# A change to a kernel

A Trainium2 kernel in Tile. Each change is traced through the code before it is run; then its result is given, and at the end why.

## The inputs

From the reference program:

~~~python
kernel_name = 'mk_sandwich_d1_jaxref_r8_a3af0e'
~~~

The reference program's inputs, by name, type and shape:

~~~text
L0_attn_x: float32 [1, 2048, 256]
L0_attn_Wq: float32 [256, 256]
L0_attn_Wk: float32 [256, 256]
L0_attn_Wv: float32 [256, 256]
L0_attn_Wo: float32 [256, 256]
L0_attn_conv_w: float32 [256, 1, 4]
L0_attn_conv_b: float32 [256]
L0_attn_Wig: float32 [256, 256]
L0_attn_big: float32 [256]
L0_attn_Wog: float32 [256, 256]
L0_attn_bog: float32 [256]
L0_attn_Wg: float32 [256, 16]
L0_attn_bg: float32 [16]
L0_attn_vnw: float32 [16]
L0_attn_vnb: float32 [16]
L0_attn_mnw: float32 [16]
L0_attn_mnb: float32 [16]
L0_attn_gnw: float32 [256]
L0_attn_gnb: float32 [256]
L0_attn_ln1w: float32 [256]
L0_attn_ln1b: float32 [256]
L0_attn_ln2w: float32 [256]
L0_attn_ln2b: float32 [256]
L0_attn_Wgate: float32 [256, 1024]
L0_attn_Wval: float32 [256, 1024]
L0_attn_Wout: float32 [1024, 256]
L0_ffn_router_w: float32 [8, 256]
L0_ffn_w_gate: float32 [8, 256, 176]
L0_ffn_w_up: float32 [8, 256, 176]
L0_ffn_w_down: float32 [8, 176, 256]
L0_ffn_sw_gate: float32 [256, 704]
L0_ffn_sw_up: float32 [256, 704]
L0_ffn_sw_down: float32 [704, 256]
L0_ffn_shared_gate_w: float32 [256]
~~~

## The kernel

This version passes the check below. Parts that the changes do not touch are left out, as marked.

~~~python
from contextlib import ExitStack
from itertools import cycle
import concourse.bass as bass
import concourse.tile as tile
from concourse import mybir
from concourse.masks import make_identity, make_upper_triangular
from concourse._compat import with_exitstack
F32 = mybir.dt.float32
U32 = mybir.dt.uint32
I32 = mybir.dt.int32
AF = mybir.ActivationFunctionType
ALU = mybir.AluOpType
AX = mybir.AxisListType
SP, PE = mybir.EngineType.SP, mybir.EngineType.PE
DVE, POOL = mybir.EngineType.DVE, mybir.EngineType.Pool
ACT = mybir.EngineType.Activation
P = 128
EPS = 1e-5
L2_EPS = 1e-12
TB = 256
TOPK = 2
@with_exitstack
def kernel_body(ctx: ExitStack, tc: tile.TileContext, a: dict, out: bass.AP):
# ... lines 24 to 26 left out
    T, C = x.shape
    H = a["Wg"].shape[1]
    D = C // H
    KC = C // P
    KCONV = a["conv_w"].shape[2]
    HALO = KCONV - 1
    FF = a["Wgate"].shape[1]
    NF = FF // P
    E, _, I = a["w_gate"].shape
    SI = a["sw_gate"].shape[1]
    GU = 2 * I
    WE = KC * GU + 2 * C
    NS = SI // P
    TAIL = SI - NS * P
    NT = TB // P
    NB = T // TB
    NH = NT * H
    NP = NT * TOPK
    assert T % TB == 0 and NT == 2 and KC == 2 and P < I <= 2 * P and TAIL == 64 and E == 8
    ES = T + P
    NR = T * TOPK // P + E - 1
    ROWS = E * ES + E * P
    const = ctx.enter_context(tc.tile_pool(name="const", bufs=1))
    wpool = ctx.enter_context(tc.tile_pool(name="weights", bufs=1))
    act = ctx.enter_context(tc.tile_pool(name="act", bufs=1))
    attention = ExitStack()
    att = attention.enter_context(
        tc.tile_pool(name="attention", bufs=1, side="right", reuse_waits="tile")
    )
    small = ctx.enter_context(tc.tile_pool(name="small", bufs=2))
    ps = ctx.enter_context(tc.tile_pool(name="ps", bufs=2, space=bass.MemoryType.PSUM))
    BANKS = {"A": 2, "B": 1, "M": 3, "S": 1, "D": 1}
    def psum(part):
        return ps.tile([P, 512], F32, tag=part, name=f"ps{part}", bufs=BANKS[part])
    ident = const.tile([P, P], F32, name="ident")
    make_identity(nc, ident)
    ones = const.tile([P, P], F32, name="ones")
    nc.gpsimd.memset(ones, 1.0)
    neg_half = const.tile([P, NT], F32, name="neg_half")
    nc.gpsimd.memset(neg_half, -0.5)
    earlier = const.tile([P, P], F32, name="earlier")
    make_upper_triangular(nc, earlier, diag=False)
    W = C + 2
    zeros = const.tile([P, W], F32, name="zeros")
    nc.gpsimd.memset(zeros, 0.0)
    nc.gpsimd.memset(zeros[:, C : C + 1], float(T * TOPK))
    first_pair_i = const.tile([P, NB * NT], I32, name="first_pair_i")
    nc.gpsimd.iota(first_pair_i, [[P * TOPK, NB * NT]], base=0, channel_multiplier=TOPK)
    first_pair = const.tile([P, NB * NT], F32, name="first_pair")
    count_i = const.tile([P, NR], I32, name="count_i")
    nc.gpsimd.iota(count_i, [[1, NR]], base=0, channel_multiplier=0)
    count = const.tile([P, NR], F32, name="count")
    experts_iota = count[:, 0:E]
    first_rows = const.tile([P, E], F32, name="first_rows")
    block_rows = const.tile([P, NR], F32, name="block_rows")
    xs = tc.dram_tile([ROWS, W], F32, name="xs")
    ys = tc.dram_tile([T * TOPK, C], F32, name="ys")
    def in_tokens(ap, b):
        return ap[b * TB : (b + 1) * TB, :].rearrange("(n p) c -> p n c", p=P)
    x_tiles = {}
    def load_x(b):
        x_tiles[b] = act.tile([P, NT, C], F32, tag="x", name=f"x_{b}", bufs=NB)
        nc.sync.dma_start(x_tiles[b], in_tokens(x, b))
    def in_rows(ap):
        return ap.rearrange("(k p) n -> p k n", p=P)
    first, gate_names = ("ln1w", "ln1b", "conv_b"), ("big", "bog")
    out_names = ("ln2w", "ln2b", "gnw", "gnb")
    setup = [act.tile([P, NT, C], F32, tag="h1", name=f"setup{i}", bufs=3) for i in range(3)]
    in_rows_, gate_rows = setup[0][0 : len(first), 0, :], setup[0][0 : len(gate_names), 1, :]
    bg_row, out_rows = setup[1][0:1, 0, :], setup[1][0 : len(out_names), 1, :]
    r_rows = setup[2][0 : E + 1, 0, :]
    load_x(0)
    for r, nm in enumerate(first):
        nc.scalar.dma_start(in_rows_[r : r + 1, :], a[nm].unsqueeze(0))
    conv_w = const.tile([P, KC, KCONV], F32, name="conv_w")
    nc.scalar.dma_start(conv_w, a["conv_w"].rearrange("(k p) o j -> p k (o j)", p=P))
    warm = const.tile([P, NT], F32, name="warm")
    nc.scalar.activation(warm, neg_half, AF.Silu)
    w_qk = att.tile([P, KC, 2 * C], F32, name="w_qk")
    nc.sync.dma_start(w_qk[:, :, C:], in_rows(a["Wk"]))
    w_v = att.tile([P, KC, C], F32, name="w_v")
    nc.sync.dma_start(w_v, in_rows(a["Wv"]))
    w_io = att.tile([P, KC, 2 * C], F32, name="w_io")
    nc.sync.dma_start(w_io[:, :, 0:C], in_rows(a["Wig"]))
    head_rows = {nm: const.tile([P, D], F32, name=nm) for nm in ("vnw", "vnb", "mnw", "mnb")}
    for r, nm in enumerate(gate_names):
        nc.scalar.dma_start(gate_rows[r : r + 1, :], a[nm].unsqueeze(0))
    bg_raw = const.tile([1, H], F32, name="bg_raw")
    nc.scalar.dma_start(bg_raw, a["bg"].unsqueeze(0))
    for nm in ("vnw", "vnb"):
        nc.scalar.dma_start(head_rows[nm], a[nm].partition_broadcast(P))
    load_x(1)
    w_g_raw = const.tile([P, KC, H], F32, name="w_g_raw")
    nc.sync.dma_start(w_g_raw, in_rows(a["Wg"]))
    nc.sync.dma_start(w_qk[:, :, 0:C], in_rows(a["Wq"]))
    nc.sync.dma_start(w_io[:, :, C:], in_rows(a["Wog"]))
    def load_out_rows():
        for r, nm in enumerate(out_names):
            nc.gpsimd.dma_start(out_rows[r : r + 1, :], a[nm].unsqueeze(0))
    def load_rows():
        for nm in ("mnw", "mnb"):
            nc.gpsimd.dma_start(head_rows[nm], a[nm].partition_broadcast(P))
        nc.gpsimd.dma_start(r_rows[0:E, :], a["router_w"])
        nc.gpsimd.dma_start(r_rows[E : E + 1, :], a["shared_gate_w"].unsqueeze(0))
    w_o = att.tile([P, KC, C], F32, name="w_o")
    nc.sync.dma_start(w_o, in_rows(a["Wo"]))
    load_x(2)
    w_gate = wpool.tile([P, KC, FF], F32, name="w_gate")
    nc.sync.dma_start(w_gate, in_rows(a["Wgate"]))
    w_val = wpool.tile([P, KC, FF], F32, name="w_val")
    nc.sync.dma_start(w_val, in_rows(a["Wval"]))
    w_out = wpool.tile([P, NF, C], F32, name="w_out")
    nc.sync.dma_start(w_out, in_rows(a["Wout"]))
    for b in range(3, NB):
        load_x(b)
    s_gu = wpool.tile([P, KC, (2 * NS + 1) * P], F32, name="s_gu")
# ... lines 143 to 147 left out
    ):
        nc.sync.dma_start(s_gu[:, :, c0:c1], in_rows(src))
    s_down = wpool.tile([P, NS + 1, C], F32, name="s_down")
    nc.sync.dma_start(s_down[:, 0:NS, :], in_rows(a["sw_down"][0 : NS * P, :]))
    nc.sync.dma_start(s_down[0:TAIL, NS, :], a["sw_down"][NS * P :, :])
    cols_a = const.tile([P, KC, len(first)], F32, name="cols_a")
    cols_b = const.tile([P, KC, len(gate_names) + 1], F32, name="cols_b")
    cols_c = const.tile([P, KC, len(out_names)], F32, name="cols_c")
    w_r = const.tile([P, KC, E + 1], F32, name="w_r")
    def to_columns(*groups):
        for src, dst in groups:
            n = src.shape[0]
            pt = psum("S")
            for k in range(KC):
                nc.tensor.transpose(
                    pt[:, k * 16 : k * 16 + n], src[:, k * P : (k + 1) * P], ident[:n, :n]
                )
            nc.vector.tensor_copy(
                dst, pt[:, 0 : KC * 16].rearrange("p (k n) -> p k n", k=KC)[:, :, 0:n]
            )
    (ln1w, ln1b, conv_b), (big_h, bog_h, bg_h), (ln2w, ln2b, gnw, gnb) = (
        [[cols[:, k, r : r + 1] for k in range(KC)] for r in range(cols.shape[2])]
        for cols in (cols_a, cols_b, cols_c)
    )
    w_g = att.tile([P, KC, C], F32, name="w_g")
    wv_sum = const.tile([P, KC * H], F32, name="wv_sum")
    wv_heads = w_v.rearrange("p k (h d) -> p (k h) d", d=D)
    def center_weights():
        nc.vector.tensor_reduce(wv_sum, wv_heads, AX.X, ALU.add)
        nc.vector.scalar_tensor_tensor(
            wv_heads, wv_sum.unsqueeze(2).to_broadcast([P, KC * H, D]), -1.0 / D, wv_heads,
            ALU.mult, ALU.add,
        )
    def spread_decay():
        nc.vector.tensor_copy(
            w_g.rearrange("p k (h r) -> p k h r", r=D),
            w_g_raw.unsqueeze(3).to_broadcast([P, KC, H, D]),
        )
    def vector_columns():
        to_columns((in_rows_, cols_a))
    def gate_columns():
        nc.vector.tensor_copy(
            bg_row.rearrange("o (h r) -> o h r", r=D), bg_raw.unsqueeze(2).to_broadcast([1, H, D])
        )
        to_columns((gate_rows, cols_b[:, :, 0:2]), (bg_row, cols_b[:, :, 2:]))
        nc.vector.tensor_scalar(cols_b, cols_b, 0.5, None, ALU.mult)
    def way_out_columns():
        to_columns((out_rows, cols_c))
        nc.vector.tensor_scalar(cols_c[:, :, 3:], cols_c[:, :, 3:], 0.5, None, ALU.mult)
        nc.vector.tensor_scalar(cols_c[:, :, 2:3], cols_c[:, :, 2:3], 2.0, None, ALU.mult)
    def tables_ready():
        to_columns((r_rows, w_r))
        nc.vector.tensor_copy(count, count_i)
        nc.vector.tensor_scalar(first_rows, experts_iota, float(ES), None, ALU.mult)
        nc.vector.tensor_scalar(block_rows, count, float(P), None, ALU.mult)
        nc.gpsimd.tensor_copy(first_pair, first_pair_i)
        nc.gpsimd.memset(seen, 0.0)
        nc.gpsimd.memset(s_down[TAIL:, NS, :], 0.0)
        nc.gpsimd.memset(shid[TAIL:, NS, :], 0.0)
    def rsqrt(part, y, t):
        w = small.tile(list(t.shape), F32, tag=f"rw{part}{t.shape[1]}", name="rw")
        nc.vector.tensor_scalar(
            y.bitcast(I32), t.bitcast(I32), -0.5, float(0x5F1FFFF9), ALU.mult, ALU.add
        )
        for by, less in ((-0.703952253, 1.68191391), (-0.50000016, 1.50000048)):
            nc.vector.tensor_tensor(w, y, y, ALU.mult)
            nc.vector.scalar_tensor_tensor(w, w, by, t, ALU.mult, ALU.mult)
            nc.vector.scalar_tensor_tensor(y, w, less, y, ALU.add, ALU.mult)
    def stats(part, src):
        nt = src.shape[1]
        st = small.tile([P, nt, 6], F32, tag=f"st{part}", name="ln_st")
        mv = small.tile([P, nt, 2], F32, tag=f"mv{part}", name="ln_mv", bufs=4)
        for n in range(nt):
            nc.vector.bn_stats(st[:, n, :], src[:, n, :])
            nc.vector.bn_aggr(mv[:, n, :], st[:, n, :])
        return mv
    def behind(*engines):
        traced, held = nc.cur_bb.bb.instructions, ExitStack()
        for engine in engines:
            last = next((i for i in reversed(traced) if i.engine == engine), None)
            if last is not None:
                held.enter_context(tc.issue_after(last))
        return held
    def scale_of(part, src):
        mv = stats(part, src)
        nt = src.shape[1]
        rs = small.tile([P, nt], F32, tag=f"rs{part}", name="ln_rs")
        nc.gpsimd.tensor_scalar(rs, mv[:, :, 1], EPS, None, ALU.add)
        nc.gpsimd.tensor_tensor(rs, rs, neg_half[:, 0:nt], ALU.pow)
        return mv, rs
    def normalize(part, dst, src, mv, rs):
        nt = src.shape[1]
        nb = small.tile([P, nt], F32, tag=f"nb{part}", name="ln_nb")
        nc.vector.scalar_tensor_tensor(nb, mv[:, :, 0], -1.0, rs, ALU.mult, ALU.mult)
        for n in range(nt):
            nc.scalar.activation(
                dst[:, n, :], src[:, n, :], AF.Identity, bias=nb[:, n : n + 1],
                scale=rs[:, n : n + 1],
            )
    def heads(t):
        return t.rearrange("p n (h d) -> p (n h) d", d=D)
    def per_head(s):
        return s.unsqueeze(2).to_broadcast([P, NH, D])
    def over_heads(row):
        return row.unsqueeze(1).to_broadcast([P, NH, D])
    def center(dst, src):
        total = small.tile([P, NH], F32, tag="hn_sum", name="hn_sum")
        nc.vector.tensor_reduce(total, heads(src), AX.X, ALU.add)
        nc.vector.scalar_tensor_tensor(
            heads(dst), per_head(total), -1.0 / D, heads(src), ALU.mult, ALU.add
        )
    def squares(part, t):
        sq = att.tile([P, NT, C], F32, tag=f"sq{part}", name="sq", bufs=2)
        nc.scalar.activation(sq, t, AF.Square)
        return sq
    def head_sums(dst, t):
        nc.vector.tensor_reduce(dst, heads(t), AX.X, ALU.add)
    def to_channels(part, src):
        pt = psum(part)
        for k in range(KC):
            for n in range(NT):
                nc.tensor.transpose(
                    pt[:, k * TB + n * P : k * TB + (n + 1) * P], src[:, n, k * P : (k + 1) * P],
                    ident,
                )
        return pt.rearrange("p (k t) -> p k t", k=KC)
    def product(po, lhs, rhs):
        for i in range(len(lhs)):
            nc.tensor.matmul(po, lhs[i], rhs[i], start=(i == 0), stop=(i == len(lhs) - 1))
    def tok(n):
        return slice(n * P, (n + 1) * P)
    live = [{} for _ in range(NB)]
    seen = const.tile([P, 2, E], F32, name="seen")
    shid = act.tile([P, NS + 1, TB], F32, name="shid")
    halo, last = [None], [None]
    def enter(b):
        t, xt = live[b], x_tiles[b]
        def enter_stats():
            mv = stats("L", xt)
            inner = small.tile([P, NT], F32, tag="inner", name=f"inner_{b}", bufs=3)
            va = small.tile([P, NT], F32, tag="va", name=f"va_{b}", bufs=3)
            nc.gpsimd.tensor_scalar(va, mv[:, :, 1], 1.0 + EPS, EPS * EPS, ALU.mult, ALU.add)
            nc.gpsimd.tensor_tensor(inner, va, neg_half, ALU.pow)
            t.update(mv=mv, inner=inner, va=va)
        def enter_back():
            mv, inner, va = t["mv"], t["inner"], t["va"]
            outer = small.tile([P, NT], F32, tag="outer", name=f"outer_{b}")
            nc.gpsimd.tensor_scalar(outer, mv[:, :, 1], EPS, None, ALU.add)
            nc.gpsimd.tensor_tensor(outer, outer, neg_half, ALU.pow)
            back = small.tile([P, NT], F32, tag="back", name=f"back_{b}", bufs=5)
            nc.gpsimd.tensor_tensor(back, va, inner, ALU.mult)
            nc.gpsimd.tensor_tensor(back, back, outer, ALU.mult)
            t.update(back=back)
        def enter_norm():
            ln = att.tile([P, NT, C], F32, tag="ln1", name=f"ln1_{b}", bufs=5)
            normalize("L", ln, xt, t["mv"], t["inner"])
            t.update(ln=ln)
        return enter_stats, enter_back, enter_norm
    def project(b):
        t = live[b]
        banks = cycle("AMAM" if b < 3 else "A")
        ss = {}
        def hT():
            hT_ = att.tile([P, KC, HALO + TB], F32, tag="hT", name=f"hT_{b}", bufs=3)
            if halo[0] is None:
                nc.gpsimd.memset(hT_[:, :, 0:HALO], 0.0)
            else:
                nc.gpsimd.tensor_copy(hT_[:, :, 0:HALO], halo[0][:, :, TB : TB + HALO])
            pt = to_channels(next(banks), t["ln"])
            for k in range(KC):
                nc.scalar.activation(
                    hT_[:, k, HALO:], pt[:, k, :], AF.Identity, bias=ln1b[k], scale=ln1w[k]
                )
            halo[0] = t["hT"] = hT_
        def tap0():
            t["xc"] = att.tile([P, KC, TB], F32, tag="xc", name=f"xc_{b}", bufs=2)
            for k in range(KC):
                nc.scalar.activation(
                    t["xc"][:, k, :], t["hT"][:, k, 0:TB], AF.Identity, bias=conv_b[k],
                    scale=conv_w[:, k, 0:1],
                )
        def tap(k, j):
            def run():
                xc = t["xc"][:, k, :]
                nc.vector.scalar_tensor_tensor(
                    xc, t["hT"][:, k, j : j + TB], conv_w[:, k, j : j + 1], xc, ALU.mult, ALU.add
                )
            run.__name__ = f"tap{j}{k}"
            return run
        def silu():
            nc.scalar.activation(t["xc"], t["xc"], AF.Silu)
        def values(name, w, bufs):
            def run():
                dst = att.tile([P, NT, C], F32, tag=name, name=f"{name}_{b}", bufs=bufs)
                po = psum(next(banks))
                for n in range(NT):
                    c0 = HALO + n * P
                    product(
                        po[:, n * C : (n + 1) * C], [t["hT"][:, k, c0 : c0 + P] for k in range(KC)],
                        [w[:, k, :] for k in range(KC)],
                    )
                nc.scalar.copy(dst, po.rearrange("p (n c) -> p n c", n=NT))
                t[name], t["sq" + name] = dst, squares("A", dst)
            run.__name__ = name
            return run
        def ksum():
            ss["kv"] = small.tile([P, 2, NH], F32, tag="ss", name=f"ss_{b}")
            head_sums(ss["kv"][:, 0, :], t["sqk"])
            nc.vector.tensor_scalar(
                ss["kv"][:, 0, :], ss["kv"][:, 0, :], 4.0, 4.0 * L2_EPS, ALU.mult, ALU.add
            )
        def vsum():
            head_sums(ss["kv"][:, 1, :], t["sqv"])
            nc.vector.tensor_scalar(
                ss["kv"][:, 1, :], ss["kv"][:, 1, :], 1.0 / D, EPS, ALU.mult, ALU.add
            )
            t["rkv"] = small.tile([P, 2 * NH], F32, tag="rkv", name=f"rkv_{b}")
            rsqrt("A", t["rkv"], ss["kv"].rearrange("p j n -> p (j n)"))
        def qsum():
            sq = small.tile([P, NH], F32, tag="ssq", name=f"ssq_{b}")
            head_sums(sq, t["sqq"])
            t["eq"] = small.tile([P, NH], F32, tag="eq", name=f"eq_{b}", bufs=3)
            nc.gpsimd.tensor_scalar(t["eq"], sq, D * EPS, D * EPS * L2_EPS, ALU.mult, ALU.add)
        def vscale():
            v, k_ = t["v"], t["k"]
            nc.vector.tensor_tensor(heads(v), heads(v), per_head(t["rkv"][:, NH:]), ALU.mult)
            nc.vector.tensor_tensor(heads(v), heads(v), over_heads(head_rows["vnw"]), ALU.mult)
            nc.vector.tensor_tensor(heads(v), heads(v), over_heads(head_rows["vnb"]), ALU.add)
            nc.vector.tensor_tensor(heads(k_), heads(k_), per_head(t["rkv"][:, 0:NH]), ALU.mult)
        def vk():
            nc.vector.tensor_tensor(t["v"], t["v"], t["k"], ALU.mult)
        def gate(name, w, off, bias, bufs):
            def run():
                g = att.tile([P, KC, TB], F32, tag=name, name=f"{name}_{b}", bufs=bufs)
                po = psum(next(banks))
                for m in range(KC):
                    c0 = off + m * P
                    product(
                        po[:, m * TB : (m + 1) * TB], [w[:, k, c0 : c0 + P] for k in range(KC)],
                        [t["xc"][:, k, :] for k in range(KC)],
                    )
                for m in range(KC):
                    nc.scalar.activation(
                        g[:, m, :], po[:, m * TB : (m + 1) * TB], AF.Tanh, bias=bias[m], scale=0.5
                    )
                if name == "decay":
                    nc.gpsimd.tensor_scalar(g, g, 0.5, 0.5, ALU.mult, ALU.add)
                t[name] = g
            run.__name__ = name
            return run
        return (
            hT, tap0, *(tap(k, j) for k in range(KC) for j in range(1, KCONV)), silu,
            values("k", w_qk[:, :, C:], 2), ksum, values("v", w_v, 2), vsum,
            values("q", w_qk[:, :, 0:C], 3), qsum, vscale, vk,
            gate("gate_in", w_io, 0, big_h, 2), gate("decay", w_g, 0, bg_h, 2),
            gate("gate_out", w_io, C, bog_h, 4),
        )
    def remember(b):
        t = live[b]
        bank = "S" if b < NB - 1 else "A"
        sm = small.tile([P, NH], F32, tag="sm", name=f"sm_{b}", bufs=2)
        rm = small.tile([P, NH], F32, tag="rm", name=f"rm_{b}", bufs=2)
        def scan():
            u = t["gate_in"]
            nc.vector.scalar_tensor_tensor(
                u, u, 1.0, to_channels(bank, t["v"]), ALU.add, ALU.mult
            )
            mem = att.tile([P, KC, TB], F32, tag="mem", name=f"mem_{b}", bufs=2)
            for k in range(KC):
                nc.vector.tensor_tensor_scan(
                    mem[:, k, :], t["decay"][:, k, :], u[:, k, :],
                    0.0 if last[0] is None else last[0][:, k, TB - 1 : TB], ALU.mult, ALU.add,
                )
            last[0] = t["mem"] = mem
        def memT():
            pt = psum(bank)
            for n in range(NT):
                for k in range(KC):
                    nc.tensor.transpose(
                        pt[:, n * C + k * P : n * C + (k + 1) * P], t["mem"][:, k, tok(n)], ident
                    )
            t["o"] = att.tile([P, NT, C], F32, tag="o", name=f"o_{b}", bufs=2)
            center(t["o"], pt.rearrange("p (n c) -> p n c", n=NT))
            t["sqo"] = squares("B", t["o"])
        def msum():
            head_sums(sm, t["sqo"])
            nc.vector.tensor_scalar(sm, sm, 1.0 / D, EPS, ALU.mult, ALU.add)
            rsqrt("B", rm, sm)
        def oscale():
            o = t["o"]
            nc.vector.tensor_tensor(heads(o), heads(o), per_head(rm), ALU.mult)
            nc.vector.tensor_tensor(heads(o), heads(o), over_heads(head_rows["mnw"]), ALU.mult)
            nc.vector.tensor_tensor(heads(o), heads(o), over_heads(head_rows["mnb"]), ALU.add)
        def oq():
            nc.vector.tensor_tensor(t["o"], t["o"], t["q"], ALU.mult)
            center(t["o"], t["o"])
            t["sqo"] = squares("B", t["o"])
        def osum():
            head_sums(sm, t["sqo"])
            nc.vector.tensor_tensor(sm, sm, t["eq"], ALU.add)
            rsqrt("B", rm, sm)
        def onorm():
            nc.vector.tensor_tensor(heads(t["o"]), heads(t["o"]), per_head(rm), ALU.mult)
        return scan, memT, msum, oscale, oq, osum, onorm
    def leave(b):
        t = live[b]
        def oT():
            pt = to_channels("B", t["o"])
            oT_ = att.tile([P, KC, TB], F32, tag="oT", name=f"oT_{b}", bufs=2)
            for k in range(KC):
                nc.scalar.activation(
                    oT_[:, k, :], pt[:, k, :], AF.Identity, bias=gnb[k], scale=gnw[k]
                )
            nc.vector.scalar_tensor_tensor(oT_, t["gate_out"], 1.0, oT_, ALU.add, ALU.mult)
            t["oT"] = oT_
        def h1():
            po = psum("B")
            h = act.tile([P, NT, C], F32, tag="h1", name=f"h1_{b}", bufs=3)
            for n in range(NT):
                product(
                    po[:, n * C : (n + 1) * C], [t["oT"][:, k, tok(n)] for k in range(KC)],
                    [w_o[:, k, :] for k in range(KC)],
                )
            for n in range(NT):
                nc.vector.scalar_tensor_tensor(
                    h[:, n, :], t["ln"][:, n, :], t["back"][:, n : n + 1],
                    po[:, n * C : (n + 1) * C], ALU.mult, ALU.add,
                )
            t["h1"] = h
        def ln2_stats():
            t["ln2"] = scale_of("B", t["h1"])
        def ln2_norm():
            ln = att.tile([P, NT, C], F32, tag="ln2", name=f"ln2_{b}", bufs=2)
            normalize("B", ln, t["h1"], *t["ln2"])
            t["ln2"] = ln
        def h2T():
            h2T_ = act.tile([P, KC, TB], F32, tag="h2T", name=f"h2T_{b}", bufs=2)
            pt = to_channels("B", t["ln2"])
            for k in range(KC):
                nc.scalar.activation(
                    h2T_[:, k, :], pt[:, k, :], AF.Identity, bias=ln2b[k], scale=ln2w[k]
                )
            t["h2T"] = h2T_
        return oT, h1, ln2_stats, ln2_norm, h2T
    def perceptron(b):
        t = live[b]
        y, h1 = x_tiles[b], t["h1"]
# ... lines 495 to 497 left out
        LAG = 2
        nothing = zeros[:, 0:C].bitcast(mybir.dt.bfloat16)
        nc.tensor.matmul(total, nothing[:, 0:P], nothing, start=True, stop=False)
        def down(f):
            for n in range(NT):
                nc.tensor.matmul(
                    total[:, n * C : (n + 1) * C], hids[f][:, tok(n)], w_out[:, f, :],
                    start=False, stop=(f == NF - 1 and n == NT - 1),
                )
        for f in range(NF):
# ... lines 508 to 510 left out
            hid = act.tile([P, TB], F32, tag="hid", name=f"hid_{b}_{f}", bufs=4)
# ... lines 512 to 525 left out
    KEEP_FROM, LATE_FROM, AHEAD = 4, 5, 3
    NG = 2 * NB
    scatters, returns = [], []
    def apart(inst, others):
        for other in others:
            tc.declare_no_dep(inst, other, reason="every pair and every padding has its own rows")
        others.append(inst)
    def after(inst, others):
        for other in others:
            tc.add_manual_dep(
                inst, other.name,
                mybir.DependencyInfo(mybir.DependencyClass.Sync, mybir.DependencyReason.DATA),
                reason="reads rows that it may have written",
            )
    def route(b):
        t = live[b]
        ln = act.tile([P, NT, W], F32, tag="ln3", name=f"ln3_{b}", bufs=2)
# ... lines 543 to 547 left out
        yT = act.tile([P, KC, TB], F32, tag="yT", name=f"yT_{b}", bufs=NB - KEEP_FROM + 1)
        nc.scalar.copy(yT, to_channels("M", ln))
        yield
        po = psum("M")
# ... lines 552 to 556 left out
        lg = small.tile([P, NT, E + 1], F32, tag="lg", name=f"lg_{b}")
# ... lines 558 to 561 left out
        top = small.tile([P, NT, E], F32, tag="top", name=f"top_{b}")
        idx = small.tile([P, NT, E], U32, tag="idx", name=f"idx_{b}")
# ... lines 564 to 566 left out
        idf = small.tile([P, NT, TOPK], F32, tag="idf", name=f"idf_{b}")
        nc.vector.tensor_copy(idf, idx[:, :, 0:TOPK])
        nc.gpsimd.tensor_copy(ln[:, :, C + 1], idf[:, :, 0])
        mask = small.tile([P, NP, E], F32, tag="mask", name=f"mask_{b}")
# ... lines 571 to 576 left out
        chosen = small.tile([P, NT, E], F32, tag="chosen", name=f"chosen_{b}")
# ... lines 578 to 584 left out
        rank = small.tile([P, NT, E], F32, tag="rank", name=f"rank_{b}")
# ... lines 586 to 589 left out
        at = small.tile([P, NT, TOPK, E], F32, tag="at", name=f"at_{b}")
# ... lines 591 to 595 left out
        rows_f = small.tile([P, NP], F32, tag="rows_f", name=f"rows_f_{b}")
        nc.vector.tensor_reduce(rows_f, at.rearrange("p n j e -> p (n j) e"), AX.X, ALU.add)
        rows = small.tile([P, NP], I32, tag="rows", name=f"rows_{b}")
# ... lines 599 to 607 left out
        th = small.tile([P, NT, 2], F32, tag="th", name=f"th_{b}")
# ... lines 609 to 611 left out
        wt = small.tile([P, NT, 3], F32, tag="wt", name=f"wt_{b}", bufs=NB)
# ... lines 613 to 617 left out
    all_banks = cycle("MAMDBMAS")
    def shared(b, banks=cycle("S")):
        t = live[b]
        rhs = [t["yT"][:, k, :] for k in range(KC)]
        def chunk(c):
            return [s_gu[:, k, c * P : (c + 1) * P] for k in range(KC)]
# ... lines 624 to 652 left out
    def new_part(b):
        part_of[b] = act.tile([P, NT, C], F32, tag="f", name=f"f_{b}", bufs=NB)
        return part_of[b]
# ... lines 656 to 658 left out
    def tables():
        pc = psum("M")
        nc.tensor.matmul(pc[:, 0:E], ones, seen[:, 0, :], start=True, stop=True)
        n_e = small.tile([P, E], F32, tag="n_e", name="n_e", bufs=1)
        nc.vector.tensor_copy(n_e, pc[:, 0:E])
        pad_i = small.tile([P, E], I32, tag="pad_i", name="pad_i", bufs=1)
# ... lines 665 to 667 left out
        full = moe.tile(shape, F32, tag="full", name="full")
# ... lines 669 to 672 left out
        blocks = small.tile([P, E], F32, tag="blocks", name="blocks", bufs=1)
        nc.vector.tensor_reduce(blocks, full, AX.X, ALU.add)
        ends = small.tile([P, E], F32, tag="ends", name="ends", bufs=1)
        nc.vector.tensor_tensor_scan(ends, ones[:, 0:E], blocks, 0.0, ALU.mult, ALU.add)
        shape = [P, NR, E]
        past = moe.tile(shape, F32, tag="past", name="past")
# ... lines 679 to 682 left out
        of = small.tile([P, NR], F32, tag="of", name="of", bufs=1)
        nc.vector.tensor_reduce(of, past, AX.X, ALU.add)
        nc.vector.tensor_tensor(past, past, blocks.unsqueeze(1).to_broadcast(shape), ALU.mult)
        start = small.tile([P, NR], F32, tag="start", name="start", bufs=1)
        nc.vector.tensor_reduce(start, past, AX.X, ALU.add)
        nc.vector.scalar_tensor_tensor(start, start, -float(P), block_rows, ALU.mult, ALU.add)
        row_i = small.tile([P, NR], I32, tag="row_i", name="row_i", bufs=1)
        nc.vector.scalar_tensor_tensor(row_i, of, float(ES), start, ALU.mult, ALU.add)
        off_i = small.tile([P, NR], I32, tag="off_i", name="off_i", bufs=1)
        nc.vector.tensor_scalar(off_i, of, float(E - 1), float(WE), ALU.min, ALU.mult)
        return pad_i, row_i, off_i, of
    why = "counted on the chip from masks, and within the tables' sizes by their construction"
    def number(ap, engine, most):
        return nc.values_load(
            ap, engines=(engine,), min_val=0, max_val=most, skip_runtime_bounds_check_because=why
        )
    def fill(pad_i):
        for e in range(E):
            at = number(pad_i[0:1, e : e + 1], SP, ROWS - P)
            apart(nc.sync.dma_start(xs[bass.ds(at, P), :], zeros).ins, scatters)
    def routed(i, row_i, off_i, of):
        at = number(row_i[0:1, i : i + 1], SP, ROWS - P)
        xb = moe.tile([P, W], F32, tag="xb", name=f"xb_{i}", bufs=4)
        after(nc.sync.dma_start(xb, xs[bass.ds(at, P), :]).ins, scatters)
        pt = psum("A")
        for k in range(KC):
            nc.tensor.transpose(pt[:, tok(k)], xb[:, tok(k)], ident)
        xT = moe.tile([P, KC, P], F32, tag="xT", name=f"xT_{i}", bufs=2)
        nc.vector.tensor_copy(xT, pt[:, 0 : KC * P].rearrange("p (k t) -> p k t", k=KC))
        pair = small.tile([P, 1], I32, tag="pair", name=f"pair_{i}", bufs=5)
# ... lines 713 to 716 left out
        off = number(off_i[0:1, i : i + 1], PE, (E - 1) * WE)
        po = psum("M")
        product(
            po[:, 0:GU], [xT[:, k, :] for k in range(KC)],
            [m_w[:, bass.ds(off + k * GU, GU)] for k in range(KC)],
        )
        h = padded[:, i % 2, :]
        nc.scalar.activation(h[:, 0:I], po[:, 0:I], AF.Silu)
        nc.vector.tensor_tensor(h[:, 0:I], h[:, 0:I], po[:, I:GU], ALU.mult)
        yield
        pt = psum("B")
        for k in range(2):
            nc.tensor.transpose(pt[:, tok(k)], h[:, tok(k)], ident)
        hT = moe.tile([P, 2, P], F32, tag="hT", name=f"hT_{i}", bufs=2)
        nc.scalar.copy(hT, pt[:, 0 : 2 * P].rearrange("p (k t) -> p k t", k=2))
        yield
        po = psum("D")
        product(
            po[:, 0:C], [hT[:, 0, :], hT[:, 1, :]],
            [m_w[:, bass.ds(off + KC * GU + k * C, C)] for k in range(2)],
        )
        yb = moe.tile([P, C], F32, tag="yb", name=f"yb_{i}", bufs=2)
        nc.scalar.copy(yb, po[:, 0:C])
        inst = nc.gpsimd.indirect_dma_start(
            out=ys, out_offset=bass.IndirectOffsetOnAxis(ap=pair, axis=0), in_=yb, in_offset=None,
            bounds_check=T * TOPK - 1, oob_is_err=False,
        ).ins
        apart(inst, returns)
    def fetch(b):
        g = [moe.tile([P, NT, C], F32, tag="g", name=f"g{n}_{b}", bufs=NG) for n in range(NT)]
        for n in range(NT):
            r0 = (b * NT + n) * P * TOPK
            pairs = ys[r0 : r0 + P * TOPK, :].rearrange("(p j) c -> p j c", j=TOPK)
            after(nc.sync.dma_start(g[n], pairs).ins, returns)
        return g
    def combine(b, n, g):
        f_ = part_of[b][:, n, :]
        for j in range(TOPK):
            share = live[b]["wt"][:, n, j : j + 1]
            if b >= LATE_FROM and not j:
                nc.scalar.activation(f_, g[n][:, j, :], AF.Copy, scale=share)
            else:
                nc.vector.scalar_tensor_tensor(f_, g[n][:, j, :], share, f_, ALU.mult, ALU.add)
    def finish(b, halves):
        scales = [(hs, *scale_of("R", part_of[b][:, hs, :])) for hs in halves]
        yield
        for hs, mv, rs in scales:
            f_ = part_of[b][:, hs, :]
            normalize("R", f_, f_, mv, rs)
            nc.vector.tensor_tensor(f_, f_, x_tiles[b][:, hs, :], ALU.add)
            nc.sync.dma_start(in_tokens(y_out, b)[:, hs, :], f_)
    def finish_last(b, n):
        f_ = part_of[b][:, n : n + 1, :]
        mv, rs = scale_of("R", f_)
        nc.vector.tensor_scalar(f_[:, 0, :], f_[:, 0, :], mv[:, 0, 0:1], None, ALU.subtract)
        nc.vector.scalar_tensor_tensor(
            f_[:, 0, :], f_[:, 0, :], rs[:, 0:1], x_tiles[b][:, n, :], ALU.mult, ALU.add
        )
        nc.sync.dma_start(in_tokens(y_out, b)[:, n : n + 1, :], f_)
    def evenly(n):
        return [(s + 0.5) * NF / n for s in range(n)]
    places = {
        "enter_stats": -4.4, "enter_back": -4.3, "enter_norm": -3.4,
        "hT": 0.2, "tap0": 0.3, "silu": 0.31, "k": 1.2, "ksum": 1.21, "v": 1.4, "vsum": 1.41,
        "q": 2.2, "qsum": 2.21, "vscale": 3.3, "vk": 4.3, "gate_in": 3.5, "decay": 4.5,
        "gate_out": 5.5,
        "scan": 8.5, "memT": 10.1, "msum": 10.11, "oscale": 11.1, "oq": 12.3, "osum": 12.31,
        "onorm": 12.32,
        "oT": 16.6, "h1": 18.6, "ln2_stats": 18.8, "ln2_norm": 19.6, "h2T": 21.2,
    }
    places.update({f"tap{j}{k}": 0.3 + 0.001 * (k * KCONV + j) for k in range(KC) for j in range(1, KCONV)})
    runs = (
        (perceptron, 3, (*range(NF), 7.8, 7.9, 8.6)),
        (route, 4, (1.4, 2.0, 4.2, 5.2, 5.3, 9.2, 10.2, 10.3)),
        (shared, NB, evenly(NS + 4)),
    )
    last_route = (1.4, 2.0, 5.6, 6.6, 6.7, 7.9, 7.9, 7.9)
    by_name = {}
    for b in range(NB):
        for part in (enter, project, remember, leave):
            for run in part(b):
                by_name[run.__name__, b] = run
    for run in (
        center_weights, spread_decay, gate_columns, way_out_columns, load_out_rows, load_rows, vector_columns,
        tables_ready,
    ):
        by_name[run.__name__, 0] = run
    opening = """
        enter_stats enter_norm vector_columns center_weights hT tap0 enter_stats:1
        tap10 tap20 tap30 tap11 tap21 tap31 k silu v spread_decay ksum enter_norm:1 q load_out_rows
        gate_columns gate_in decay enter_stats:2 vsum hT:1 tap0:1 load_rows enter_back vscale vk gate_out scan
        qsum k:1 tap10:1 tap20:1 way_out_columns memT ksum:1 tap30:1 tap11:1 v:1 enter_back:1 msum enter_norm:2
        oscale oq q:1 hT:2 tap21:1 tap31:1 silu:1 osum onorm vsum:1 k:2 gate_in:1 oT tap0:2 decay:1 enter_back:2
        h1 gate_out:1 ln2_stats qsum:1 v:2 ln2_norm ksum:2 vscale:1 h2T q:2 vk:1 tables_ready
    """
    for line in opening.split():
        name, b = line.rsplit(":", 1) if ":" in line else (line, "0")
        with behind(DVE, POOL, ACT, PE):
            by_name.pop((name, int(b)))()
    def behind_all(run):
        with behind(DVE, POOL):
            run()
    for b in range(NB):
        if ("enter_stats", b) in by_name:
            by_name["enter_stats", b] = lambda run=by_name["enter_stats", b]: behind_all(run)
    steps = [(b * NF + places[name], 0, run) for (name, b), run in by_name.items() if name in places]
    for order, (part, first, at) in enumerate(runs):
        for b in range(KEEP_FROM if part is shared else NB):
            run = shared(b, cycle("SAA")) if part is shared else part(b)
            for place in last_route if part is route and b == NB - 1 else at:
                place = min(place, 7.9) if b == NB - 1 else place
                steps.append(((b + first) * NF + place, order + 1, lambda run=run: next(run, None)))
    steps.sort(key=lambda s: s[:2])
    closed = False
    for place, _, run in steps:
        if place >= (NB + 2) * NF and not closed:
            closed = True
            attention.close()
            moe = ctx.enter_context(
                tc.tile_pool(name="experts", bufs=1, side="right", reuse_waits="tile")
            )
            m_w = moe.tile([P, E * WE], F32, name="m_w")
            m_we = m_w.rearrange("p (e w) -> p e w", e=E)
            nc.gpsimd.memset(m_we[:, :, KC * GU + C :], 0.0)
            for k in range(KC):
                for j, nm in enumerate(("w_gate", "w_up")):
                    c0 = k * GU + j * I
                    nc.sync.dma_start(
                        m_we[:, :, c0 : c0 + I], a[nm][:, k * P : (k + 1) * P, :].rearrange("e p i -> p e i")
                    )
            nc.sync.dma_start(
                m_we[:, :, KC * GU : KC * GU + C], a["w_down"][:, 0:P, :].rearrange("e p h -> p e h")
            )
            nc.sync.dma_start(
                m_we[0 : I - P, :, KC * GU + C :], a["w_down"][:, P:, :].rearrange("e p h -> p e h")
            )
        run()
    pad_i, row_i, off_i, of = tables()
# ... lines 855 to 858 left out
    padded = moe.tile([P, 2, C], F32, name="padded")
    nc.gpsimd.memset(padded[:, :, I:], 0.0)
    late = {b: shared(b, all_banks) for b in range(LATE_FROM, NB)}
    for _ in range(AHEAD):
        next(late[LATE_FROM])
    blocks = [routed(i, row_i, off_i, of) for i in range(NR)]
    for i in range(NR + 3):
        for lag in range(4):
            if 0 <= i - lag < NR:
                next(blocks[i - lag], None)
    order = (5, 0, 1, 6, 2, 3, 7, 4)
    for b in range(LATE_FROM, NB):
        new_part(b)
    fetched = {b: fetch(b) for b in order}
    jobs = []
    ends = []
    for b in order:
# ... lines 876 to 879 left out
        if b < LATE_FROM:
            run = finish(b, [slice(0, NT)])
            ends += [lambda run=run: next(run, None)] * 2
    jobs = iter(jobs + ends)
    def work():
        next(jobs, lambda: None)()
# ... lines 886 to 896 left out
_ATTN = [
# ... lines 898 to 901 left out
_FFN = [
    "router_w", "w_gate", "w_up", "w_down", "sw_gate", "sw_up", "sw_down", "shared_gate_w",
]
_INS = {f"L0_attn_{n}": n for n in _ATTN} | {f"L0_ffn_{n}": n for n in _FFN}
_OUT_SHAPE = (1, 2048, 256)
def kernel(**inputs):
# ... lines 908 to 912 left out
    for name, short in _INS.items():
        v = _np.ascontiguousarray(inputs[name])
        arrays[f"in_{name}_dram"] = v
        args[short] = nc.dram_tensor(
            f"in_{name}_dram", v.shape, mybir.dt.from_np(v.dtype), kind="ExternalInput"
        ).ap()
    out = nc.dram_tensor("out_dram", _OUT_SHAPE, F32, kind="ExternalOutput").ap()
# ... lines 920 to 924 left out
~~~

## The check

Each version is built for the chip and then run in the instruction-level simulator with its race detector on. The run must end, and the outputs must be finite and agree with the reference within bounds. A version can fail by a data race, a semaphore race, a deadlock, NaN or inf, wrong values, a read of memory that it has not written, or a refusal by the build. The simulator fills memory that was never written with NaN and refuses most reads of bytes that still belong to an earlier tile. Tile gives a tile its slot at its first write; tiles of one tag take their slots in the order in which the code first writes them, while other ready work may be reordered; a deadlock over slots is found when the kernel is built.

## Change 1, to the kernel above

~~~diff
--- before.py
+++ after.py
@@ -81,6 +81,13 @@
     block_rows = const.tile([P, NR], F32, name="block_rows")
     xs = tc.dram_tile([ROWS, W], F32, name="xs")
     ys = tc.dram_tile([T * TOPK, C], F32, name="ys")
+    def behind(*engines):
+        traced, held = nc.cur_bb.bb.instructions, ExitStack()
+        for engine in engines:
+            last = next((i for i in reversed(traced) if i.engine == engine), None)
+            if last is not None:
+                held.enter_context(tc.issue_after(last))
+        return held
     def in_tokens(ap, b):
         return ap[b * TB : (b + 1) * TB, :].rearrange("(n p) c -> p n c", p=P)
     x_tiles = {}
@@ -95,13 +102,16 @@
     in_rows_, gate_rows = setup[0][0 : len(first), 0, :], setup[0][0 : len(gate_names), 1, :]
     bg_row, out_rows = setup[1][0:1, 0, :], setup[1][0 : len(out_names), 1, :]
     r_rows = setup[2][0 : E + 1, 0, :]
+    warm = const.tile([P, NT], F32, name="warm")
+    nc.vector.memset(warm, 0.0)
+    nc.scalar.activation(warm, warm, AF.Silu)
     load_x(0)
+    loads = ExitStack()
+    loads.enter_context(behind(ACT))
     for r, nm in enumerate(first):
         nc.scalar.dma_start(in_rows_[r : r + 1, :], a[nm].unsqueeze(0))
     conv_w = const.tile([P, KC, KCONV], F32, name="conv_w")
     nc.scalar.dma_start(conv_w, a["conv_w"].rearrange("(k p) o j -> p k (o j)", p=P))
-    warm = const.tile([P, NT], F32, name="warm")
-    nc.scalar.activation(warm, neg_half, AF.Silu)
     w_qk = att.tile([P, KC, 2 * C], F32, name="w_qk")
     nc.sync.dma_start(w_qk[:, :, C:], in_rows(a["Wk"]))
     w_v = att.tile([P, KC, C], F32, name="w_v")
@@ -115,6 +125,7 @@
     nc.scalar.dma_start(bg_raw, a["bg"].unsqueeze(0))
     for nm in ("vnw", "vnb"):
         nc.scalar.dma_start(head_rows[nm], a[nm].partition_broadcast(P))
+    loads.close()
     load_x(1)
     w_g_raw = const.tile([P, KC, H], F32, name="w_g_raw")
     nc.sync.dma_start(w_g_raw, in_rows(a["Wg"]))
@@ -221,13 +232,6 @@
             nc.vector.bn_stats(st[:, n, :], src[:, n, :])
             nc.vector.bn_aggr(mv[:, n, :], st[:, n, :])
         return mv
-    def behind(*engines):
-        traced, held = nc.cur_bb.bb.instructions, ExitStack()
-        for engine in engines:
-            last = next((i for i in reversed(traced) if i.engine == engine), None)
-            if last is not None:
-                held.enter_context(tc.issue_after(last))
-        return held
     def scale_of(part, src):
         mv = stats(part, src)
         nt = src.shape[1]
@@ -256,8 +260,9 @@
         nc.vector.scalar_tensor_tensor(
             heads(dst), per_head(total), -1.0 / D, heads(src), ALU.mult, ALU.add
         )
+    SQ = {"A": 2, "B": 2}
     def squares(part, t):
-        sq = att.tile([P, NT, C], F32, tag=f"sq{part}", name="sq", bufs=2)
+        sq = att.tile([P, NT, C], F32, tag=f"sq{part}", name="sq", bufs=SQ[part])
         nc.scalar.activation(sq, t, AF.Square)
         return sq
     def head_sums(dst, t):
@@ -802,12 +807,12 @@
     ):
         by_name[run.__name__, 0] = run
     opening = """
-        enter_stats enter_norm vector_columns center_weights hT tap0 enter_stats:1
-        tap10 tap20 tap30 tap11 tap21 tap31 k silu v spread_decay ksum enter_norm:1 q load_out_rows
-        gate_columns gate_in decay enter_stats:2 vsum hT:1 tap0:1 load_rows enter_back vscale vk gate_out scan
-        qsum k:1 tap10:1 tap20:1 way_out_columns memT ksum:1 tap30:1 tap11:1 v:1 enter_back:1 msum enter_norm:2
-        oscale oq q:1 hT:2 tap21:1 tap31:1 silu:1 osum onorm vsum:1 k:2 gate_in:1 oT tap0:2 decay:1 enter_back:2
-        h1 gate_out:1 ln2_stats qsum:1 v:2 ln2_norm ksum:2 vscale:1 h2T q:2 vk:1 tables_ready
+        enter_stats enter_norm vector_columns center_weights hT tap0 enter_stats:1 gate_columns
+        tap10 tap20 tap30 tap11 tap21 tap31 k silu enter_norm:1 v spread_decay ksum q load_out_rows
+        gate_in decay vsum hT:1 tap0:1 enter_stats:2 vscale vk gate_out scan enter_norm:2
+        k:1 qsum tap10:1 tap20:1 memT ksum:1 v:1 hT:2 tap30:1 tap11:1 load_rows enter_back q:1 msum
+        oscale k:2 v:2 oq vsum:1 tap21:1 tap31:1 silu:1 osum q:2 onorm way_out_columns enter_back:1 oT
+        gate_in:1 tap0:2 h1 decay:1 gate_out:1 ln2_stats qsum:1 ln2_norm ksum:2 vscale:1 h2T vk:1 enter_back:2 tables_ready
     """
     for line in opening.split():
         name, b = line.rsplit(":", 1) if ":" in line else (line, "0")
~~~

### Trace

1. Hunks in diff order.
 - `behind` moves above the loads; its body is unchanged.
 - `warm` is set by `nc.vector.memset`, then Silu in place, before `load_x(0)`. `loads` holds `behind(ACT)` over the first scalar-queue DMAs and is closed before `load_x(1)`.
 - The old `warm` activation, which read `neg_half`, is removed.
 - `SQ = {"A": 2, "B": 2}` feeds `bufs` of tags `sqA` and `sqB`.
 - `opening` is reordered. It touches tags `sqA`, `sqB`, `k`, `v`, `q`, `ss`, `rkv`, `xc`, `h1` and the `S`, `A`, `M`, `B` banks.

2. `behind` and `warm`. `behind(ACT)` searches the traced list for the last ACT instruction. Is there one at its first use? `nc.scalar.activation(warm, warm, AF.Silu)` has just been traced, so it is that one. Only ACT-engine instructions gain an edge to it; the Sync loads do not. The Silu itself waits only for a memset that has no inputs. The memset writes all [128, 2] fp32 before the activation reads them, and the in-place operands are SBUF and legal for ScalarE. The edges point backwards and form no cycle.

3. Names and setup rows. `gate_columns` now runs before `load_out_rows`. It writes `bg_row` from `bg_raw` (loaded through the scalar queue) and transposes `gate_rows`, also loaded. Does this disturb tag `h1` with its 3 slots? First writes go setup0 (DMA), setup1 (now `bg_row`), setup2 (`load_rows`), then `h1_0`. `h1_0` needs setup0, whose readers `vector_columns` and `gate_columns` are both earlier. `cols_b` is scaled before `gate_in`. `load_rows` precedes `oscale`, which reads `mnw` and `mnb`. `load_out_rows` precedes `way_out_columns`, which precedes `oT`. Each producer is still traced ahead of its reader.

4. Small tags. `ss` has 2 slots: ksum:0, vsum:0, ksum:1, vsum:1, ksum:2, so `ss_2` takes `ss_0`'s slot after vsum:0. For `rkv`, only block 0 and block 1 are written in the opening. `xc_2` (tap0:2) takes `xc_0`'s slot, last read by gate_out:0, which is earlier. `v_2` takes `v_0`'s slot, last read by the transposes in scan:0, earlier. `k_2` takes `k_0`'s slot, last read by vk:0, earlier. `inner` and `va` have 3 slots and only three blocks enter here. These close.

5. Tag `sqA`, 2 slots. Each of k, v and q ends with `squares("A", dst)`; the readers are ksum, vsum and qsum. First trips in the new order:
 - k:0 puts sqk0 in slot 0.
 - v:0 puts sqv0 in slot 1.
 - ksum:0 frees slot 0, and q:0 puts sqq0 there.
 - vsum:0 frees slot 1, and k:1 takes it.
 - qsum:0 frees slot 0; ksum:1 frees slot 1; v:1 puts sqv1 in slot 0.
 - q:1 puts sqq1 in slot 1.
 At this point both slots hold unread tiles: sqv1 until vsum:1, and sqq1 until qsum:1.

6. Next comes `msum oscale k:2 v:2 oq vsum:1 ...`. Does k:2 block for ever? Its ACT square needs slot 0, which vsum:1 frees. vsum:1 is on VectorE behind the last DVE instruction of `oq`, which is the `scalar_tensor_tensor` of `center`. That one needs `o` and `q_0`, and `oscale` and `msum` before it need the sqB square from memT, traced ahead of k:2. No step in that DVE chain needs an ACT instruction after k:2's square. VectorE can therefore reach vsum:1, and sqk2 gets its slot although it is traced earlier. This place alone closes.

7. Does v:2 also close? Its square puts sqv2 in `sqA` after sqk2. The remaining slot is slot 1, holding sqq1, whose only reader is `head_sums(sq, t["sqq"])` in qsum:1. Could sqk2's slot be used instead? It is read by ksum:2, later still than qsum:1. Either way a late DVE reduction has to come first.

8. What stands between v:2 and qsum:1 in the new string: `oq vsum:1 tap21:1 tap31:1 silu:1 osum q:2 onorm way_out_columns enter_back:1 oT gate_in:1 tap0:2 h1 decay:1 gate_out:1 ln2_stats qsum:1`. Every entry is run under `with behind(DVE, POOL, ACT, PE)`.
 - `oq` ends with `t["sqo"] = squares("B", t["o"])`, an ACT instruction. The last ACT instruction traced before it is v:2's `nc.scalar.activation(sq, t, AF.Square)`, so the sqB square is queued behind it.
 - `osum` starts with `head_sums(sm, t["sqo"])`, so it needs that sqB square. The rest of `osum`, through `rsqrt`, depends on `sm`.
 - `onorm` is DVE and reads `rm`. The DVE work of `oT`, `h1` and `ln2_stats` depends on its result by data as well: `oT` transposes `o`, `h1` consumes `oT`, and ln2_stats reads `h1`.
 - qsum:1's reduce is traced under `behind(DVE)` with the last DVE instruction of `ln2_stats`, a `bn_aggr` over `h1`, as its anchor.

9. Joined up: v:2's square waits for sqq1's slot, which waits for qsum:1. qsum:1 waits behind `ln2_stats`, which needs `h1`, then `oT`, then `onorm`, then `osum`. `osum` needs the sqB square, and that is held behind v:2's square on ACT. The loop is closed, and each edge is a data edge, a slot release or an explicit `issue_after` edge. Can reordering break it? Reordering moves ready work only, and no member is ever ready. ScalarE is strict FIFO by the Trainium skill's TensorE page, so the chip offers no way around either.

10. Was this true of the old order? There, vsum:1 comes before k:2, qsum:1 before v:2, and ksum:2 before q:2, so two slots sufficed. The new order pulls k:2 and v:2 ahead of vsum:1 and qsum:1 while `SQ["A"]` stays 2. The new dictionary adds no slot.

11. Remaining place: q:2 precedes ksum:2 as well, and its square is behind v:2's on ACT, so it stalls with it. `sqB` goes memT, msum, oq, osum with two slots and closes. Space does not grow, since both counts remain 2.

12. Ranking: the slot cycle at v:2 holds on every schedule and is met while slots are being assigned, before any data moves. No race, unwritten read or illegal operand was found ahead of it. The forecast is a deadlock over `sqA` slots found when the kernel is built.

Verdict before the run: it deadlocks (chance of passing: 4 in 100).

### Result

The version deadlocked.

~~~text
DeadlockException: Deadlock detected!
Tile psD_1040 (needed by I-1041, InstMatmult from kernel.py::505) is waiting for a slot of tag 'D' of pool 'ps' (bufs=1); all of that tag's slots are held by psD_744.
Tile sq_471 (needed by I-472, InstActivation from kernel.py::266) is waiting for a slot of tag 'sqA' of pool 'attention' (bufs=2); all of that tag's slots are held by sq_440, sq_462.
If the tiles on a line above must be live at the same time, raise bufs= for their tag or give some of them another tag.
  line 925, in kernel: with tile.TileContext(nc) as tc:
~~~

## Trying a fix

Steps 7 to 9 found it. sq_471, awaited by I-472, fits sqv2; holders sq_440 and sq_462 fit sqq1 and sqk2. `SQ["A"]` is raised to 4. `sqB` strictly alternates write and read, so one slot serves and offsets half the space.

~~~diff
--- before.py
+++ after.py
@@ -261,5 +261,5 @@
             heads(dst), per_head(total), -1.0 / D, heads(src), ALU.mult, ALU.add
         )
-    SQ = {"A": 2, "B": 2}
+    SQ = {"A": 4, "B": 1}
     def squares(part, t):
         sq = att.tile([P, NT, C], F32, tag=f"sq{part}", name="sq", bufs=SQ[part])
~~~

With four slots, sqv1, sqq1, sqk2 and sqv2 coexist, and vsum:1, traced before q:2, frees one for sqq2 without needing a later ACT square. Every `sqB` reader is traced before the next `sqB` write. The pool grows by one tile, 2048 bytes per partition; left-out sizes leave the space total unproved. The psD_1040 line is likely only a consequence of the stall. Space or another hidden slot loop is the remaining risk. Chance of passing: 85 in 100.

The patched version was refused by the build.

~~~text
ValueError: Not enough space for pool "small" with 7.5625 kb per partition, max_allocated=0 in MemoryType.SB. There was 6.625 kb per partition left
  Pool allocated at kernel.py:56
  line 926, in kernel: kernel_body(tc, args, out)
~~~

### A second try, on top of the first

The run shows that the first patch fell short on space; scheduling was not reached, so its slot cause is untested. Pool "small" needs 7.5625 kb per partition and 6.625 kb were left, a shortage of 0.9375 kb. `SQ` went from four squares to five, each `NT * C * 4` = 2048 bytes, or 2 kb, in `attention`. Without that growth 8.625 kb remain, enough for "small". `SQ["A"]` stays at 4. With that kept, a repair has to return at least 0.9375 kb elsewhere. Tag `ln2` has two tiles of 2 kb, yet `ln2_norm` writes one at place 19.6 and `h2T` reads it last at 21.2; the next block's write comes NF places later, with NF likely 8. One slot therefore serves, and the opening stays as the change set it.

~~~diff
--- before.py
+++ after.py
@@ -483,5 +483,5 @@
             t["ln2"] = scale_of("B", t["h1"])
         def ln2_norm():
-            ln = att.tile([P, NT, C], F32, tag="ln2", name=f"ln2_{b}", bufs=2)
+            ln = att.tile([P, NT, C], F32, tag="ln2", name=f"ln2_{b}", bufs=1)
             normalize("B", ln, t["h1"], *t["ln2"])
             t["ln2"] = ln
~~~

The attention pool returns to its former total, under which the build reached scheduling, so "small" fits again. Each `ln2` write then waits only for transposes traced earlier, in the preceding block's `h2T`, and the opening holds block 0's alone. Four `sqA` slots still cover sqv1, sqq1, sqk2 and sqv2, with vsum:1 freeing one before q:2. The remaining risk is another slot loop or a race that the two build failures hid. Chance of passing: 88 in 100.

The patched version passed the check.

The run confirms that four `sqA` slots schedule this `opening`, and that one slot each for `sqB` and `ln2` fits the space and passes; it was not run on a chip. Neither single slot was tested alone. The patch cures the fault for the check and keeps the new order. It gives up the overlap of two `sqB` squares and of two `ln2` tiles. The ids fit the printed code: sq_440 to sq_462 is 22, the tiles and instructions from q:1's square through `msum` and `oscale` to k:2's, and sq_462 to sq_471 is 9, those from k:2's square to v:2's.

## Why change 1 failed

A slot must not wait for a reader that is ordered, by data, by `issue_after` or by the wait for another slot, behind the slot's own next writer. This follows from the code and the message. Before the change, the order of the sums protected two slots: each reduction that freed a square was traced before the square that took its place.

The refusal of the first patch showed a second rule: slots come out of one space total. More slots for a tag in `attention` leave less for `small`, even where the schedule closes. Removing the second `ln2` slot paid for the last of the new ones.

On a chip. The build stops while the instructions are being ordered, so no program exists and nothing reaches a chip.

The trace in hindsight. Step 9 decided it, on the live count of steps 5 to 7 and the ACT and DVE edges of step 8. The runs bear out the slot count: four slots pass with the order untouched. As step 11 says, q:2 is written ahead of ksum:2 in the failing order, and ahead of qsum:1 too; the patched version has four slots for `sqA`. The trace does not foresee the psD line, which is likely a consequence: `D` keeps its single bank in the patched version, and that passes. Nor does it foresee how little space is left, which came up only once slots were added. No earlier refusal by the build appeared in the first run, so the doubts closed in steps 2 to 4 did not stop it first.

To carry over. When steps are reordered under `issue_after` edges, count the live tiles of each tag at every first write, and check that the reader which frees the slot does not depend, through data, queue edges or waits for other slots, on that very write. Where slots are added, count the bytes that they take from the other pools.
